# A change to a kernel

A Trainium2 kernel in raw Bass. Each change is traced through the code before it is run; then its result is given, and at the end why.

## The inputs

From the reference program:

~~~python
kernel_name = 'mk_gnn_ffn_d1_gnn_r8_6b59af'
~~~

The reference program's inputs, by name, type and shape:

~~~text
x: float32 [1250, 512]
src: int32 [20000]
dst: int32 [20000]
L0_gnn_Wq: float32 [512, 2048]
L0_gnn_bq: float32 [2048]
L0_gnn_Wk: float32 [512, 2048]
L0_gnn_bk: float32 [2048]
L0_gnn_Wv: float32 [512, 2048]
L0_gnn_bv: float32 [2048]
L0_gnn_Wskip: float32 [512, 2048]
L0_gnn_bskip: float32 [2048]
L0_gnn_Wlin: float32 [2048, 512]
L0_gnn_blin: float32 [512]
L0_gnn_gamma: float32 [512]
L0_gnn_beta: float32 [512]
L0_ffn_and_w1: float32 [160, 160]
L0_ffn_and_b1: float32 [160]
L0_ffn_and_w2: float32 [160, 160]
L0_ffn_and_b2: float32 [160]
L0_ffn_or_w1: float32 [160, 160]
L0_ffn_or_b1: float32 [160]
L0_ffn_or_w2: float32 [160, 160]
L0_ffn_or_b2: float32 [160]
L0_ffn_xor_w1: float32 [160, 160]
L0_ffn_xor_b1: float32 [160]
L0_ffn_xor_w2: float32 [160, 160]
L0_ffn_xor_b2: float32 [160]
~~~

## The kernel

This version passes the check below. Parts that the changes do not touch are left out, as marked.

~~~python
from contextlib import ExitStack
import numpy as np
import concourse.bass as bass
from concourse import mybir
F32 = mybir.dt.float32
F32R = mybir.dt.float32r
BF16 = mybir.dt.bfloat16
# ... lines 8 to 13 stand in the diff
N = 1250
E = 20000
D = 512
H = 4
P = 128
R = 125
NT = N // R
ET = E // R
KC = D // P
# ... lines 23 to 26 left out
SCALE = 1.0 / float(np.sqrt(D))
MASKED = 1.0e30
EPS = 1e-5
BANK = 512
HID = 160
FEAT = 6
ROUND = 12582912.0
# ... lines 34 to 39 stand in the diff
    return range(max(0, share * d - MARGIN), min(ET, share * (d + 1) + MARGIN))
def operands(p):
    h, kind = divmod(p, 3)
    return [5 * h + 2 * kind + i for i in range(2 if kind < K_PROD else 1)]
def graph_layer(nc, x, src, dst, weights, bias_cols, blin, gamma, beta, mlp_w1, mlp_w2, mlp_b2, out):
    mats = nc.dram_tensor("products", [2 * H, P, 2, KC, D], F32).ap()
    with ExitStack() as ctx:
        at = [(nc.sbuf_base + 63) // 64 * 64]
        sizes = {F32: 4, F32R: 4, I32: 4, BF16: 2, F16: 2, U16: 2}
        def put(name, shape, dt):
            t = nc.alloc_sbuf_tensor_at(name, shape, dt, offset=at[0])
            at[0] += (int(np.prod(shape[1:])) * sizes[dt] + 31) // 32 * 32
            return t
# ... lines 53 to 59 stand in the diff
        g0 = put("g0", [P, H, KC], F32)
        u_parts = put("u_parts", [P, KC, 2, H], F32R)
        u_full = put("u_full", [P, H, KC], F32)
# ... lines 63 to 71 stand in the diff
        nbias = put("nbias", [P, NT], F32)
        zsum = put("zsum", [P, NT], F32)
# ... lines 74 to 84 left out
        small = ones
        arena = at[0]
# ... lines 87 to 97 stand in the diff
        bsum = put("bsum", [P, H], F32)
# ... lines 99 to 110 left out
        maskb = put("maskb", [P, N], BF16)
        prob = [put(f"prob{i}", [P, N], F32) for i in range(2)]
# ... lines 113 to 124 left out
        ps_s = ctx.enter_context(nc.psum_tensor("ps_s", [P, 3 * BANK], F32))
        ps_t = ctx.enter_context(nc.psum_tensor("ps_t", [P, 2, BANK], F32))
        ps_o = ctx.enter_context(nc.psum_tensor("ps_o", [P, BANK], F32))
        ps_r = ctx.enter_context(nc.psum_tensor("ps_r", [P, 2, BANK], F32))
        wbank = [ps_t[:, 0, :], ps_t[:, 1, :], ps_o[:, :], ps_r[:, 0, :]]
        ps_brow = ps_r[0:4, 1, :]
# ... lines 131 to 137 stand in the diff
                                                   [sem(f"out_done{i}") for i in range(3)])
        ids_ready, consts_ready = sem("ids_ready"), sem("consts_ready")
        hi_ready, split_ready = sem("hi_ready"), sem("split_ready")
# ... lines 141 to 147 stand in the diff
        pool_step = sem("pool_step")
        bias_parts, u_ready, cd_done, cd_ready, total_done, total_ready = (
            sem("bias_parts"), sem("u_ready"), sem("cd_done"), sem("cd_ready"), sem("total_done"),
            sem("total_ready"))
        brow_done, brow_saved, bcast_done, bcast_saved = (sem("brow_done"), sem("brow_saved"),
                                                          sem("bcast_done"), sem("bcast_saved"))
        skip_done, skip_free = sem("skip_done"), sem("skip_free")
        again_ready, again_used, again_saved = sem("again_ready"), sem("again_used"), sem("again_saved")
        count_final = sem("count_final")
        rot_done, rot_hi, rot_free = sem("rot_done"), sem("rot_hi"), sem("rot_free")
        scores_done, mask_ready, top_ready, shift_ready, nbias_ready, exp_done, prob_ready, zcl_ready = (
            sem("scores_done"), sem("mask_ready"), sem("top_ready"), sem("shift_ready"),
            sem("nbias_ready"), sem("exp_done"), sem("prob_ready"), sem("zcl_ready"))
        zinv_ready = sem("zinv_ready")
        pt_done, pt_hi, pt_free = sem("pt_done"), sem("pt_hi"), sem("pt_free")
        out_ps, acc_ready = sem("out_ps"), sem("acc_ready")
        tail_step = sem("tail_step")
        h_var, h_rstd, h_norm, h_res = sem("h_var"), sem("h_rstd"), sem("h_norm"), sem("h_res")
        z_var, z_rstd, z_norm = sem("z_var"), sem("z_rstd"), sem("z_norm")
        feat_ready, featT_ready, z_final, o_ready = (sem("feat_ready"), sem("featT_ready"), sem("z_final"),
                                                     sem("o_ready"))
# ... lines 169 to 172 left out
        fill = {}
        for last in (False, True):
            c = NT
            for k in range(NT + 6):
                if k % 2 and k < NT - 1:
                    fill[last, "t", k] = c
                    c += 2
                if last and 0 <= k - 5 < NT:
                    fill[last, "hid", k - 5] = c
                    c += 2
# ... lines 183 to 188 stand in the diff
        def _(sp):
# ... lines 190 to 201 left out
            sp.dma_start(gbuf[:].bitcast(F32), mats[0]).then_inc(g_in, 16)
            sp.dma_start(mbuf[:].bitcast(F32), mats[1]).then_inc(m_in, 16)
            for h in range(H - 1):
                sp.wait_ge(rot_done, rot(h, 10))
                sp.dma_start(mbuf[:].bitcast(F32), mats[2 * h + 3]).then_inc(m_in, 16)
                sp.wait_ge(rot_done, rot(h, 18))
                sp.dma_start(gbuf[:].bitcast(F32), mats[2 * h + 2]).then_inc(g_in, 16)
            sp.wait_ge(rot_done, rot(H - 1, 10))
# ... lines 210 to 226 left out
        def _(pool):
# ... lines 228 to 257 left out
            def link(ins):
                steps[0] += 1
                ins.then_inc(pool_step, 1)
                pool.wait_ge(pool_step, steps[0])
            def factors(t, ready):
# ... lines 263 to 266 left out
                nc.gpsimd.tensor_scalar(nmr[0:R, t:t + 1], nmr[0:R, t:t + 1], -1.0, None,
                                        ALU.mult).then_inc(ready, 1)
            pool.wait_ge(tail_in, 80)
            for k in range(2, NT + 5):
                if k - 2 < NT:
# ... lines 272 to 279 left out
                    nc.gpsimd.tensor_tensor(a, a, xres[0:R, :], ALU.add).then_inc(h_res, 1)
# ... lines 281 to 283 left out
                if 0 <= k - 5 < NT:
                    t = k - 5
                    pool.wait_ge(z_final, t + 1)
                    nc.gpsimd.tensor_tensor(xz[t % 3][0:R, :], xz[t % 3][0:R, :], acc[0:R, t, :],
                                            ALU.add).then_inc(o_ready, 1)
        @block.scalar
        def _(act):
            def split_hi(p):
                for n in operands(p):
                    act.wait_ge(stage_in[n % 2], 16 * (n // 2 + 1))
# ... lines 294 to 300 stand in the diff
                if p + 1 < 3 * H:
                    split_hi(p + 1)
                h, kind = divmod(p, 3)
                for i in range(KC):
                    if kind == K_PROD:
                        if h == H - 1:
                            act.wait_ge(prod_free, 4 * p + i + 1)
                            if i == 0:
                                act.wait_ge(prod_out, 64 * H)
                            nc.scalar.activation(prod[0][:, i, :], acc[:, i, :], ACT.Copy).then_inc(prod_hi, 1)
                        continue
                    act.wait_ge(prod_done, 4 * p + i + 1)
# ... lines 313 to 322 stand in the diff
                        nc.scalar.activation(xT[0][:, :, R * t:R * t + R],
# ... lines 324 to 330 stand in the diff
                act.wait_ge(rot_done, r + 1)
                if kind == "y":
                    nc.scalar.activation(y[0:R, 0, a, :], ps_r[0:R, local % 2, :], ACT.Copy).then_inc(rot_hi, 1)
                    return
                g, half, head = a
                for j in range(2):
                    c = 2 * half + j
# ... lines 338 to 345 stand in the diff
                                         ps_t[0:R, (3 * d + j) % 2, 0:w * R].rearrange("p (k r) -> p k r", k=w),
                                         ACT.Copy).then_inc(pt_hi, 1)
            def tail(k):
                if 0 <= k - 2 < NT:
                    t = k - 2
                    act.wait_ge(h_rstd, t + 1)
                    normed(acc[0:R, t, :], t, h_norm)
                if 0 <= k - 3 < NT:
                    t = k - 3
                    act.wait_ge(z_rstd, t + 1)
                    if t >= 3:
                        act.wait_ge(out_done[t % 3], 16 * (t // 3))
                    normed(xz[t % 3][0:R, :], t, z_norm)
            def normed(dst, t, ready):
                nc.scalar.activation(dst, acc[0:R, t, :], ACT.Identity, scale=rstd[0:R, t:t + 1],
                                     bias=nmr[0:R, t:t + 1]).then_inc(ready, 1)
            act.wait_ge(uv_free, H)
            for half in range(2):
                rotating_hi(0, half - 2, "t", (0, half, 0))
            act.wait_ge(count_final, 1)
            mask(0, 0)
            for h in range(H):
# ... lines 368 to 394 stand in the diff
            def link(ins):
                steps[0] += 1
                ins.then_inc(dve_step, 1)
                dve.wait_ge(dve_step, steps[0])
# ... lines 399 to 404 left out
            def onehots(d, some):
                for t in some:
# ... lines 407 to 414 stand in the diff
            def save_product(p):
                h, kind = divmod(p, 3)
                for i in range(KC):
                    dve.wait_ge(prod_done, 4 * p + i + 1)
                    if kind == K_PROD:
# ... lines 420 to 422 left out
                        else:
                            ins = nc.vector.tensor_tensor(a, wbank[i], a, ALU.add)
                        ins.then_inc(prod_free, 1)
                        continue
                    dve.wait_ge(prod_hi, 4 * (2 * h + kind) + i + 1)
                    ins = nc.vector.tensor_tensor(prod[1][:, i, :], wbank[i], prod[0][:, i, :].bitcast(F32),
                                                  ALU.subtract)
# ... lines 430 to 436 stand in the diff
                link(nc.vector.tensor_copy(bpart[:, :, 2 * b], bcol[:, b, :]))
                link(nc.vector.tensor_tensor(bpart[:, :, 2 * b + 1], bcol[:, b, :],
                                             bpart[:, :, 2 * b].bitcast(F32), ALU.subtract))
# ... lines 440 to 445 stand in the diff
                    split_lo(p + 1)
                if p == 1:
                    dve.wait_ge(ln_rstd, 1)
                    for t in range(NT):
                        nc.vector.tensor_scalar(acc[0:R, t, :], acc[0:R, t, :], mv[0:R, t, 0:1],
                                                rstd[0:R, t:t + 1], ALU.subtract, ALU.mult).then_inc(xn_ready, 1)
                if kind == G_PROD:
# ... lines 453 to 463 stand in the diff
                        nc.vector.bn_stats(stats[0:R, t, :], acc[0:R, t, :]).then_inc(dve_step, 1)
# ... lines 465 to 476 left out
            for i in range(KC):
                dve.wait_ge(prod_hi, 8 * H + i + 1)
                nc.vector.tensor_tensor(prod[1][:, i, :], acc[:, i, :], prod[0][:, i, :].bitcast(F32),
                                        ALU.subtract).then_inc(ksplit_ready, 1)
            uf = u_full[:].rearrange("p h k -> p k h")
            dve.wait_ge(uv_free, H)
# ... lines 483 to 488 left out
            link(nc.vector.tensor_copy(cconst[0:R, :], ps_cc))
            link(nc.vector.tensor_reduce(cd[0:R], ps_cd, AX_X, ALU.add))
# ... lines 491 to 512 stand in the diff
            nc.vector.tensor_copy(vrow_bc[0:R, :], ps_t[0:R, 0, :]).then_inc(bcast_saved, 1)
            nc.vector.tensor_tensor(srow_bc[0:R, :], ps_t[0:R, 1, :], srow_bc[0:R, :],
                                    ALU.add).then_inc(bcast_saved, 1)
            dve.wait_ge(bcast_saved, 2)
            dve.wait_ge(count_final, 1)
            for t in range(NT):
                dve.wait_ge(skip_done, t + 1)
                bank = ps_o[0:R, :] if t % 2 == 0 else ps_r[0:R, 0, :]
                nc.vector.scalar_tensor_tensor(out=acc[0:R, t, :], in0=vrow_bc[0:R, :], scalar=has[0:R, t:t + 1],
                                               in1=bank, op0=ALU.mult, op1=ALU.add).then_inc(skip_free, 1)
                dve.wait_ge(skip_free, t + 1)
# ... lines 524 to 530 stand in the diff
                                            y[0:R, 0, a, :].bitcast(F32), ALU.subtract).then_inc(rot_free, 1)
                    return
                g, half, head = a
                for j in range(2):
                    c = 2 * half + j
                    ins = nc.vector.scalar_tensor_tensor(
                        out=tT[g % 2][:, 1, c, :], in0=ps_r[:, local % 2, GC * j:GC * j + GC],
# ... lines 538 to 545 stand in the diff
                                            ps_t[0:R, (3 * d + j) % 2, 0:w * R].rearrange("p (k r) -> p k r", k=w),
                                            pT[d % 2][0:R, 0, a:a + w, :].bitcast(F32),
                                            ALU.subtract).then_inc(pt_free, 1)
            def add_out(h, d):
                n = NT * h + d
                dve.wait_ge(out_ps, n + 1)
                dve.wait_ge(zinv_ready, n + 1)
                nc.vector.scalar_tensor_tensor(out=acc[0:R, d, :], in0=ps_o[0:R, :], scalar=zinv[0:R, d:d + 1],
                                               in1=acc[0:R, d, :], op0=ALU.mult, op1=ALU.add).then_inc(acc_ready, 1)
# ... lines 555 to 590 left out
            def feat_copy(t):
                local = fill[True, "feat", t]
# ... lines 593 to 595 left out
            def results(t):
                z = xz[t % 3]
                local = fill[True, "hid", t]
# ... lines 599 to 606 left out
                ins = nc.vector.tensor_tensor(s_y, s_y, b2_bc[0:R, :].unsqueeze(1).broadcast_to([R, 2, 3]),
# ... lines 608 to 626 left out
                nc.vector.tensor_tensor(o, o, hot, ALU.add).then_inc(z_final, 1)
            def tail(k):
                if 0 <= k - 2 < NT:
                    dve.wait_ge(acc_ready, NT * H + k - 1)
                    moments(k - 2, acc[0:R, k - 2, :], h_var)
                if 0 <= k - 3 < NT:
                    dve.wait_ge(h_res, k - 2)
                    moments(k - 3, acc[0:R, k - 3, :], z_var)
                if 0 <= k - 4 < NT:
                    features(k - 4)
                    feat_copy(k - 4)
            for half in range(2):
                rotating_lo(0, half - 2, "t", (0, half, 0))
            for h in range(H):
                last = h == H - 1
                for t in range(NT):
                    rotating_lo(h, t, "y", t)
                if last:
# ... lines 645 to 650 stand in the diff
                        nc.vector.tensor_tensor_reduce(prob[d % 2][0:R, :], ps_s[0:R, 0:N], maskb[0:R, :], 1.0,
                                                       -0.1 * MASKED, ALU.subtract, ALU.max,
                                                       top[0:R, d:d + 1]).then_inc(top_ready, 1)
                        dve.wait_ge(top_ready, n + 1)
                        nc.vector.tensor_tensor(shift[0:R, d:d + 1], top[0:R, d:d + 1], cd[0:R, d, h:h + 1],
                                                ALU.add).then_inc(shift_ready, 1)
# ... lines 657 to 676 stand in the diff
                                                ALU.max).then_inc(zcl_ready, 1)
                        dve.wait_ge(zcl_ready, n + 1)
                        nc.vector.reciprocal(zinv[0:R, d:d + 1], zcl[0:R, d:d + 1]).then_inc(zinv_ready, 1)
                    if last and 0 <= d - 5 < NT:
# ... lines 681 to 686 stand in the diff
        def _(pe):
# ... lines 688 to 691 left out
            def product(p):
                h, kind = divmod(p, 3)
# ... lines 694 to 696 left out
                for i in range(KC):
                    if p:
                        pe.wait_ge(prod_free, 4 * (p - 1) + i + 1)
# ... lines 700 to 702 left out
                    cols = slice(P * i, P * i + P)
                    for k in range(KC):
                        if h == 0 and kind != G_PROD and k == KC - 1:
                            for kk in range(KC):
                                for s in range(2):
                                    nc.tensor.matmul(o[:, P * kk:P * kk + P], left[s][:, kk, cols], ident_r[:],
                                                     start=False, stop=False)
                        ins = mm3(o, [left[s][:, k, cols] for s in range(2)], [right[s][:, k, :] for s in range(2)],
# ... lines 711 to 720 stand in the diff
                                    for s in range(2):
# ... lines 722 to 737 left out
                        ins.then_inc(brow_done, 1)
# ... lines 739 to 761 stand in the diff
                            pe.wait_ge(prod_free, 4 + t + 1)
# ... lines 763 to 765 left out
                        for k in range(KC):
# ... lines 767 to 773 stand in the diff
                    for s in range(2):
                        nc.tensor.matmul(ps_s[0:R, 8 * t:8 * t + 8], xT[s][:, k, R * t:R * t + R],
# ... lines 776 to 789 stand in the diff
                for k in range(KC):
# ... lines 791 to 799 stand in the diff
                        pe.wait_ge(again_saved, d)
                    def step(t, start, stop):
                        pe.wait_ge(again_ready, ET * d + t + 1)
                        for c, w in COLS:
                            ins = nc.tensor.matmul(ps_s[0:R, c:c + w], onehot_dst[0][0:R, :],
                                                   onehot_src[0][0:R, c:c + w], start=start, stop=stop)
                        ins.then_inc(again_used, 1)
                    step(0, True, False)
# ... lines 808 to 813 stand in the diff
                    pe.wait_ge(rot_free, r - 1)
                for j in range(2):
                    c = 2 * half + j
                    for k in range(KC):
                        ins = mm3(ps_r[:, local % 2, GC * j:GC * j + GC],
# ... lines 819 to 842 stand in the diff
                                                  prob[d % 2][0:R, R * (a + k):R * (a + k) + R], ident[0:R, 0:R])
# ... lines 844 to 854 stand in the diff
            pe.wait_ge(g_in, 16)
            pe.wait_ge(skip_free, NT)
            pe.wait_ge(brow_saved, 1)
            for half in range(2):
                score_side(0, half - 2, half, 0, 0)
# ... lines 860 to 862 left out
            for h in range(H):
                last = h == H - 1
                pe.wait_ge(m_in, 16 * (h + 1))
                for t in range(NT):
                    r = rot(h, t)
                    pe.wait_ge(rot_free, r - 1)
                    for k in range(KC):
# ... lines 870 to 883 stand in the diff
                            local = fill[True, "hid", t] + r
                            pe.wait_ge(rot_free, rot(h, local) - 1)
                            if r == 0:
                                pe.wait_ge(tail_in, 80)
                                pe.wait_ge(rot_free, rot(h, fill[True, "feat", t]) + 1)
                            nc.tensor.matmul(ps_r[0:R, local % 2, 0:3 * HID], featT[:, r, :], w1_sb[:],
# ... lines 890 to 895 stand in the diff
                        pe.wait_ge(rot_free, rot(h, local) - 1)
                        pe.wait_ge(feat_ready, t + 1)
                        for r in range(2):
                            ins = nc.tensor.transpose(ps_r[0:FEAT, local % 2, R * r:R * r + R],
# ... lines 900 to 912 stand in the diff
    import concourse.bacc as _bacc
# ... lines 914 to 948 left out
~~~

## The check

Each version is built for the chip and then run in the instruction-level simulator with its race detector on. The run must end, and the outputs must be finite and agree with the reference within bounds. A version can fail by a data race, a semaphore race, a deadlock, NaN or inf, wrong values, a read of memory that it has not written, or a refusal by the build. The simulator fills memory that was never written with NaN and refuses most reads of bytes that still belong to an earlier tile.

## Change 1, to the kernel above

~~~diff
--- before.py
+++ after.py
@@ -8,6 +8,7 @@
 F16 = mybir.dt.float16
 I32 = mybir.dt.int32
 U16 = mybir.dt.uint16
+U8 = mybir.dt.uint8
 ALU = mybir.AluOpType
 ACT = mybir.ActivationFunctionType
 AX_X = mybir.AxisListType.X
@@ -34,6 +35,8 @@
 LO_HI_OUT = 80
 G_PROD, M_PROD, K_PROD = range(3)
 COLS = [(0, 512), (512, 512), (1024, N - 1024)]
+PLANES = 3
+NP = -(-N // PLANES)
 PT_GROUPS = [(0, 4), (4, 4), (8, 2)]
 def window(d):
     share = ET // NT
@@ -53,7 +56,7 @@
         def sem(name):
             return ctx.enter_context(nc.semaphore(name))
         xT = [put(f"xT_{s}", [P, KC, N], F32R) for s in ("hi", "lo")]
-        count = put("count", [P, NT, N], U16)
+        count = put("count", [P, NT, PLANES * NP + 1], U16)
         acc = put("acc", [P, NT, D], F32)
         ident = put("ident", [P, P], F32)
         ident_r = put("ident_r", [P, P], F32R)
@@ -63,9 +66,11 @@
         cd = put("cd", [P, NT, H], F32)
         cconst = put("cconst", [P, H], F32)
         rowsum = put("rowsum", [P, NT], F32)
+        planesum = put("planesum", [P, NT, PLANES + 1], F32)
         has = put("has", [P, NT], F32)
         total = put("total", [1, 1], F32)
         total_i = put("total_i", [1, 1], I32)
+        bytesum = put("bytesum", [1, PLANES + 1], F32)
         ones = put("ones", [P, P], F32)
         top = put("top", [P, NT], F32)
         shift = put("shift", [P, NT], F32)
@@ -87,11 +92,14 @@
         opnd = [[put(f"opnd{i}_{s}", [P, KC, D], F32R) for s in ("hi", "lo")] for i in range(4)]
         stage = [put(f"stage{i}", [P, KC, D], F32) for i in range(2)]
         prod = [put(f"prod_{s}", [P, KC, D], F32R) for s in ("hi", "lo")]
-        onehot_src = [put(f"onehot_src{i}", [P, N], BF16) for i in range(4)]
+        onehot_src = [put(f"onehot_src{i}", [P, N if i == 0 else NP + 1], BF16) for i in range(4)]
         onehot_dst = [put(f"onehot_dst{i}", [P, R], BF16) for i in range(4)]
         node_id = put("node_id", [P, N], F16)
         edge_i = put("edge_i", [P, 2, ET], I32)
         edge_f = put("edge_f", [P, 2, ET], F32)
+        edge_p = put("edge_p", [P, 2, ET], F32)
+        plane = [put(f"plane{i}", [P, ET], F32) for i in range(2)]
+        packed = put("packed", [P, NP + 1], I32)
         bcol = put("bcol", [P, 4, H * KC], F32)
         bpart = put("bpart", [P, H * KC, 8], F32R)
         bprod = put("bprod", [P, H * KC], F32)
@@ -131,7 +139,7 @@
         ps_uv = ps_s[:, 2 * BANK + 256:2 * BANK + 272].rearrange("p (a b) -> p a b", b=2)
         ps_cd = ps_s[0:R, 0:NT * 2 * H].rearrange("p (t s h) -> p t h s", s=2, h=H)
         ps_cc = ps_s[0:R, NT * 2 * H:NT * 2 * H + H]
-        ps_total = ps_s[0:1, BANK:BANK + NT]
+        ps_total = ps_s[0:1, BANK:BANK + NT * (PLANES + 1)]
         x_in, edges_in, bias_in, tail_in = sem("x_in"), sem("edges_in"), sem("bias_in"), sem("tail_in")
         stage_in = [sem("stage_in0"), sem("stage_in1")]
         prod_out, g_in, m_in, xres_in, out_done = (sem("prod_out"), sem("g_in"), sem("m_in"), sem("xres_in"),
@@ -141,7 +149,8 @@
         prod_done, prod_hi, prod_free = sem("prod_done"), sem("prod_hi"), sem("prod_free")
         ksplit_ready = sem("ksplit_ready")
         uv_done, uv_free = sem("uv_done"), sem("uv_free")
-        onehot_ready, onehot_used, count_saved = sem("onehot_ready"), sem("onehot_used"), sem("count_saved")
+        onehot_ready, onehot_used, packed_ready, count_saved = (sem("onehot_ready"), sem("onehot_used"),
+                                                                sem("packed_ready"), sem("count_saved"))
         ln_var, ln_rstd, xn_ready = sem("ln_var"), sem("ln_rstd"), sem("xn_ready")
         xt_done, xt_hi, xt_free = sem("xt_done"), sem("xt_hi"), sem("xt_free")
         dve_step = sem("dve_step")
@@ -183,6 +192,12 @@
                 if last and 0 <= k - 4 < NT:
                     fill[last, "feat", k - 4] = c
                     c += 1
+        def side_fills(last, k):
+            if k % 2 and k < NT - 1:
+                return [(fill[last, "t", k] + half, k // 2 + 1, half) for half in range(2)]
+            if not last and k in (NT, NT + 1):
+                return [(8 + k, 0, k - NT)]
+            return []
         def rot(h, local):
             return 2 + 20 * h + local
         @block.sync
@@ -294,7 +309,19 @@
                     if n >= 4:
                         act.wait_ge(prod_done, 4 * last_use(n - 4) + 4)
                     nc.scalar.activation(opnd[n % 4][0][:], stage[n % 2][:], ACT.Copy).then_inc(hi_ready, 1)
+            def save_counts(d):
+                act.wait_ge(onehot_used, sum(len(window(t)) for t in range(d + 1)))
+                if d:
+                    act.wait_ge(count_saved, (PLANES + 1) * d)
+                nc.scalar.activation(packed[0:R, 0:NP], ps_s[0:R, 0:NP], ACT.Copy).then_inc(packed_ready, 1)
+                act.wait_ge(packed_ready, d + 1)
+                planes = packed[0:R, 0:NP].bitcast(U8).rearrange("p (n b) -> p b n", b=4)
+                for b in range(PLANES + 1):
+                    to = count[0:R, d, NP * b:NP * b + NP] if b < PLANES else onehot_src[0][0:R, NP + 1:2 * NP + 1]
+                    nc.scalar.activation(to, planes[:, b, :], ACT.Copy,
+                                         accum_out=planesum[0:R, d, b:b + 1]).then_inc(count_saved, 1)
             split_hi(0)
+            save_counts(0)
             act.wait_ge(consts_ready, 1)
             nc.scalar.activation(ident_r[:], ident[:], ACT.Copy).then_inc(consts_ready, 1)
             for p in range(3 * H):
@@ -313,10 +340,8 @@
                     if i == 0 and p:
                         act.wait_ge(prod_out, 32 * (2 * h + kind))
                     nc.scalar.activation(prod[0][:, i, :], wbank[i], ACT.Copy).then_inc(prod_hi, 1)
-                if p < NT:
-                    act.wait_ge(onehot_used, sum(len(window(d)) for d in range(p + 1)))
-                    nc.scalar.activation(count[0:R, p, :], ps_s[0:R, 0:N], ACT.Copy,
-                                         accum_out=rowsum[0:R, p:p + 1]).then_inc(count_saved, 1)
+                if p + 1 < NT:
+                    save_counts(p + 1)
                 if p == 1:
                     for t in range(NT):
                         act.wait_ge(xt_done, t + 1)
@@ -324,7 +349,7 @@
                                              wbank[t % 4][:, 0:KC * R].rearrange("p (k r) -> p k r", k=KC),
                                              ACT.Copy).then_inc(xt_hi, 1)
             def mask(n, d):
-                nc.scalar.activation(maskb[0:R, :], count[0:R, d, :], ACT.Relu, scale=-MASKED,
+                nc.scalar.activation(maskb[0:R, :], count[0:R, d, 0:N], ACT.Relu, scale=-MASKED,
                                      bias=big[0:R, 0:1]).then_inc(mask_ready, 1)
             def rotating_hi(h, local, kind, a):
                 r = rot(h, local)
@@ -338,8 +363,9 @@
                     ins = nc.scalar.activation(tT[g % 2][:, 0, c, :], ps_r[:, local % 2, GC * j:GC * j + GC],
                                                ACT.Identity, bias=g0[:, head, c:c + 1])
                 ins.then_inc(rot_hi, 1)
-            def pt_high(h, d):
-                for j, (a, w) in enumerate(PT_GROUPS):
+            def pt_high(h, d, groups):
+                for j in groups:
+                    a, w = PT_GROUPS[j]
                     m = 3 * (NT * h + d) + j
                     act.wait_ge(pt_done, m + 1)
                     nc.scalar.activation(pT[d % 2][0:R, 0, a:a + w, :],
@@ -368,27 +394,23 @@
                 last = h == H - 1
                 for t in range(NT):
                     rotating_hi(h, t, "y", t)
-                for d in range(NT):
+                for d in range(NT + 5 if last else NT + 2):
                     n = NT * h + d
-                    act.wait_ge(nbias_ready, n + 1)
-                    nc.scalar.activation(prob[d % 2][0:R, :], prob[d % 2][0:R, :], ACT.Exp, scale=SCALE,
-                                         bias=nbias[0:R, d:d + 1]).then_inc(exp_done, 1)
-                    if not (last and d == NT - 1):
-                        act.wait_ge(top_ready, n + 1)
-                        mask(n + 1, (d + 1) % NT)
-                    if d % 2 and d < NT - 1:
-                        for half in range(2):
-                            rotating_hi(h, fill[last, "t", d] + half, "t", (d // 2 + 1, half, h))
-                    if d:
-                        pt_high(h, d - 1)
+                    if 0 <= d - 2 < NT:
+                        pt_high(h, d - 2, [2])
+                    if d < NT:
+                        act.wait_ge(nbias_ready, n + 1)
+                        nc.scalar.activation(prob[d % 2][0:R, :], prob[d % 2][0:R, :], ACT.Exp, scale=SCALE,
+                                             bias=nbias[0:R, d:d + 1]).then_inc(exp_done, 1)
+                        if not (last and d == NT - 1):
+                            act.wait_ge(top_ready, n + 1)
+                            mask(n + 1, (d + 1) % NT)
+                    for local, g, half in side_fills(last, d):
+                        rotating_hi(h, local, "t", (g, half, h if g else h + 1))
+                    if 0 <= d - 1 < NT:
+                        pt_high(h, d - 1, [0, 1])
                     if last:
                         tail(d)
-                pt_high(h, NT - 1)
-                if not last:
-                    for half in range(2):
-                        rotating_hi(h, 18 + half, "t", (0, half, h + 1))
-            for k in range(NT, NT + 4):
-                tail(k)
         @block.vector
         def _(dve):
             steps = [0]
@@ -407,8 +429,9 @@
                     i = made[0]
                     if i >= 4:
                         dve.wait_ge(onehot_used, i - 3)
-                    nc.vector.tensor_scalar(onehot_src[i % 4][0:R, :], node_id[0:R, :], edge_f[0:R, 0, t:t + 1],
-                                            None, ALU.is_equal)
+                    nc.vector.tensor_scalar(onehot_src[i % 4][0:R, 0:NP], node_id[0:R, 0:NP],
+                                            edge_p[0:R, 0, t:t + 1], edge_p[0:R, 1, t:t + 1],
+                                            ALU.is_equal, ALU.mult)
                     nc.vector.tensor_scalar(onehot_dst[i % 4][0:R, :], node_id[0:R, R * d:R * d + R],
                                             edge_f[0:R, 1, t:t + 1], None, ALU.is_equal).then_inc(onehot_ready, 1)
                     made[0] += 1
@@ -430,7 +453,18 @@
                     ins.then_inc(prod_free, 1)
             dve.wait_ge(edges_in, 32)
             link(nc.vector.tensor_copy(edge_f[0:R], edge_i[0:R]))
+            source = edge_f[0:R, 0, :]
+            for i in range(2):
+                link(nc.vector.tensor_scalar(plane[i][0:R, :], source, float(NP * (i + 1)), None, ALU.is_ge))
+            link(nc.vector.scalar_tensor_tensor(out=edge_p[0:R, 0, :], in0=plane[0][0:R, :], scalar=-float(NP),
+                                                in1=source, op0=ALU.mult, op1=ALU.add))
+            link(nc.vector.scalar_tensor_tensor(out=edge_p[0:R, 0, :], in0=plane[1][0:R, :], scalar=-float(NP),
+                                                in1=edge_p[0:R, 0, :], op0=ALU.mult, op1=ALU.add))
+            link(nc.vector.tensor_scalar(edge_p[0:R, 1, :], plane[0][0:R, :], 255.0, 1.0, ALU.mult, ALU.add))
+            link(nc.vector.scalar_tensor_tensor(out=edge_p[0:R, 1, :], in0=plane[1][0:R, :], scalar=65280.0,
+                                                in1=edge_p[0:R, 1, :], op0=ALU.mult, op1=ALU.add))
             dve.wait_ge(ids_ready, 1)
+            onehots(0, window(0)[0:12])
             split_lo(0)
             dve.wait_ge(bias_in, 32)
             for b in range(4):
@@ -440,6 +474,7 @@
             link(nc.vector.tensor_tensor(bprod[:], bcol[:, 0, :], bcol[:, 1, :], ALU.mult))
             nc.vector.tensor_reduce(bsum[:], bprod[:].rearrange("p (h k) -> p h k", h=H), AX_X,
                                     ALU.add).then_inc(bias_parts, 1)
+            onehots(0, window(0)[12:])
             for p in range(3 * H):
                 h, kind = divmod(p, 3)
                 if p + 1 < 3 * H:
@@ -453,11 +488,11 @@
                     dve.wait_ge(uv_done, h + 1)
                     nc.vector.tensor_reduce(u_full[:, h, :], ps_uv[:, 0:KC, :], AX_X, ALU.add)
                     nc.vector.tensor_reduce(g0[:, h, :], ps_uv[:, KC:2 * KC, :], AX_X, ALU.add).then_inc(uv_free, 1)
-                if p < NT:
-                    onehots(p, window(p)[0:4])
+                if p + 1 < NT:
+                    onehots(p + 1, window(p + 1)[0:4])
                 save_product(p)
-                if p < NT:
-                    onehots(p, window(p)[4:])
+                if p + 1 < NT:
+                    onehots(p + 1, window(p + 1)[4:])
                 if p == 0:
                     dve.wait_ge(x_in, 16)
                     for t in range(NT):
@@ -491,22 +526,30 @@
             nc.vector.tensor_tensor(cd[0:R], cd[0:R], cconst[0:R, :].unsqueeze(1).broadcast_to([R, NT, H]),
                                     ALU.add).then_inc(cd_ready, 1)
             dve.wait_ge(total_done, 1)
-            link(nc.vector.tensor_reduce(total[:], ps_total, AX_X, ALU.add))
+            link(nc.vector.tensor_reduce(bytesum[:], ps_total.rearrange("p (t b) -> p b t", b=PLANES + 1), AX_X,
+                                         ALU.add))
+            link(nc.vector.tensor_scalar(bytesum[:, PLANES:], bytesum[:, PLANES:], 1.0e6, None, ALU.mult))
+            link(nc.vector.tensor_reduce(total[:], bytesum[:], AX_X, ALU.add))
+            link(nc.vector.tensor_scalar(total[:], total[:], float(E), None, ALU.not_equal))
             nc.vector.tensor_copy(total_i[:], total[:]).then_inc(total_ready, 1)
+            link(nc.vector.tensor_reduce(rowsum[0:R, :], planesum[0:R, :, 0:PLANES], AX_X, ALU.add))
             dve.wait_ge(total_ready, 1)
-            counted = dve.value_load(total_i[0:1, 0:1], min_val=0, max_val=E)
-            with dve.If(counted < E):
+            missed = dve.value_load(total_i[0:1, 0:1], min_val=0, max_val=1)
+            with dve.If(missed > 0):
                 for d in range(NT):
-                    with dve.Fori(0, ET) as t:
-                        dve.wait_ge(again_used, ET * d + t)
+                    def rows_again(t):
                         nc.vector.tensor_scalar(onehot_src[0][0:R, :], node_id[0:R, :],
                                                 edge_f[0:R, 0, bass.ds(t, 1)], None, ALU.is_equal)
                         nc.vector.tensor_scalar(onehot_dst[0][0:R, :], node_id[0:R, R * d:R * d + R],
                                                 edge_f[0:R, 1, bass.ds(t, 1)], None,
                                                 ALU.is_equal).then_inc(again_ready, 1)
+                    rows_again(0)
+                    with dve.Fori(1, ET) as t:
+                        dve.wait_ge(again_used, ET * d + t)
+                        rows_again(t)
                     dve.wait_ge(again_used, ET * (d + 1))
                     nc.vector.tensor_reduce(rowsum[0:R, d:d + 1], ps_s[0:R, 0:N], AX_X, ALU.add)
-                    nc.vector.tensor_copy(count[0:R, d, :], ps_s[0:R, 0:N]).then_inc(again_saved, 1)
+                    nc.vector.tensor_copy(count[0:R, d, 0:N], ps_s[0:R, 0:N]).then_inc(again_saved, 1)
                 dve.wait_ge(again_saved, NT)
             nc.vector.tensor_scalar(has[0:R, :], rowsum[0:R, :], 0.0, None, ALU.is_gt).then_inc(count_final, 1)
             dve.wait_ge(bcast_done, 1)
@@ -524,7 +567,7 @@
                 nc.vector.tensor_tensor(acc[0:R, t, :], acc[0:R, t, :], srow_bc[0:R, :],
                                         ALU.add).then_inc(acc_ready, 1)
             def rotating_lo(h, local, kind, a):
-                highs = local if kind == "y" or local < 0 or h < H - 1 else NT + 2 * (a[0] - 1) + a[1]
+                highs = local if kind == "y" or h < H - 1 else NT + 2 * (a[0] - 1) + a[1]
                 dve.wait_ge(rot_hi, rot(h, highs) + 1)
                 if kind == "y":
                     nc.vector.tensor_tensor(y[0:R, 1, a, :], ps_r[0:R, local % 2, :],
@@ -538,8 +581,9 @@
                         scalar=g0[:, head, c:c + 1], in1=tT[g % 2][:, 0, c, :].bitcast(F32),
                         op0=ALU.add, op1=ALU.subtract)
                 ins.then_inc(rot_free, 1)
-            def pt_low(h, d):
-                for j, (a, w) in enumerate(PT_GROUPS):
+            def pt_low(h, d, groups):
+                for j in groups:
+                    a, w = PT_GROUPS[j]
                     m = 3 * (NT * h + d) + j
                     dve.wait_ge(pt_hi, m + 1)
                     nc.vector.tensor_tensor(pT[d % 2][0:R, 1, a:a + w, :],
@@ -645,6 +689,8 @@
                     dve.wait_ge(tail_in, 80)
                 for d in range(NT + 6 if last else NT + 2):
                     n = NT * h + d
+                    if 0 <= d - 2 < NT:
+                        pt_low(h, d - 2, [2])
                     if d < NT:
                         dve.wait_ge(scores_done, n + 1)
                         dve.wait_ge(mask_ready, n + 1)
@@ -657,20 +703,12 @@
                         dve.wait_ge(shift_ready, n + 1)
                         nc.vector.tensor_scalar(nbias[0:R, d:d + 1], cd[0:R, d, h:h + 1], shift[0:R, d:d + 1],
                                                 SCALE, ALU.subtract, ALU.mult).then_inc(nbias_ready, 1)
-                    if d % 2 and d < NT - 1:
-                        for half in range(2):
-                            rotating_lo(h, fill[last, "t", d] + half, "t", (d // 2 + 1, half, h))
-                    if 1 <= d <= NT:
-                        pt_low(h, d - 1)
-                    if d == NT and not last:
-                        add_out(h, d - 2)
-                        for half in range(2):
-                            rotating_lo(h, 18 + half, "t", (0, half, h + 1))
-                        continue
+                    for local, g, half in side_fills(last, d):
+                        rotating_lo(h, local, "t", (g, half, h if g else h + 1))
                     if d < NT:
                         dve.wait_ge(exp_done, n + 1)
                         nc.vector.tensor_tensor_reduce(prob[d % 2][0:R, :], prob[d % 2][0:R, :],
-                                                       count[0:R, d, :], 1.0, 0.0, ALU.mult, ALU.add,
+                                                       count[0:R, d, 0:N], 1.0, 0.0, ALU.mult, ALU.add,
                                                        zsum[0:R, d:d + 1]).then_inc(prob_ready, 1)
                         dve.wait_ge(prob_ready, n + 1)
                         nc.vector.tensor_scalar(zcl[0:R, d:d + 1], zsum[0:R, d:d + 1], 1.0e-30, None,
@@ -681,6 +719,8 @@
                         results(d - 5)
                     if 2 <= d < NT + 2:
                         add_out(h, d - 2)
+                    if 0 <= d - 1 < NT:
+                        pt_low(h, d - 1, [0, 1])
                     if last:
                         tail(d)
         @block.tensor
@@ -711,10 +751,9 @@
                                   k == 0, k == KC - 1)
                     ins.then_inc(prod_done, 1)
                     if kind == G_PROD and i == 0:
+                        pe.wait_ge(bias_parts, 1)
                         if h:
-                            pe.wait_ge(count_saved, p)
-                        else:
-                            pe.wait_ge(bias_parts, 1)
+                            pe.wait_ge(uv_free, h)
                         for a, (w, b) in enumerate(((left, 1), (right, 0))):
                             for c in range(KC):
                                 for k in range(KC):
@@ -739,23 +778,20 @@
             used = [0]
             def count_tile(d):
                 if d:
-                    pe.wait_ge(count_saved, d)
-                if d % 3 == 0:
-                    pe.wait_ge(uv_free, d // 3 + 1)
+                    pe.wait_ge(packed_ready, d)
                 for t in window(d):
                     i = used[0]
                     pe.wait_ge(onehot_ready, i + 1)
-                    for c, w in COLS:
-                        ins = nc.tensor.matmul(ps_s[0:R, c:c + w], onehot_dst[i % 4][0:R, :],
-                                               onehot_src[i % 4][0:R, c:c + w], start=(t == window(d)[0]),
-                                               stop=(t == window(d)[-1]))
-                    ins.then_inc(onehot_used, 1)
+                    nc.tensor.matmul(ps_s[0:R, 0:NP], onehot_dst[i % 4][0:R, :], onehot_src[i % 4][0:R, 0:NP],
+                                     start=(t == window(d)[0]),
+                                     stop=(t == window(d)[-1])).then_inc(onehot_used, 1)
                     used[0] += 1
+            count_tile(0)
             pe.wait_ge(consts_ready, 6)
             for p in range(3 * H):
                 product(p)
-                if p < NT:
-                    count_tile(p)
+                if p + 1 < NT:
+                    count_tile(p + 1)
                 if p == 1:
                     for t in range(NT):
                         if t < 4:
@@ -767,7 +803,6 @@
                             ins = nc.tensor.transpose(wbank[t % 4][:, R * k:R * k + R],
                                                       acc[0:R, t, P * k:P * k + P], ident[0:R, 0:R])
                         ins.then_inc(xt_done, 1)
-            pe.wait_ge(count_saved, NT)
             pe.wait_ge(u_ready, 1)
             for t in range(NT):
                 for k in range(KC):
@@ -776,14 +811,14 @@
                                          u_parts[:, k, :, :].rearrange("p s h -> p (s h)"),
                                          start=(k == 0 and s == 0), stop=(k == KC - 1 and s == 1))
             nc.tensor.matmul(ps_cc, ones[:, 0:R], bsum[:], start=True, stop=True).then_inc(cd_done, 1)
-            nc.tensor.matmul(ps_total, ones[0:R, 0:1], rowsum[0:R, :], start=True, stop=True).then_inc(total_done, 1)
+            pe.wait_ge(count_saved, (PLANES + 1) * NT)
+            nc.tensor.matmul(ps_total, ones[0:R, 0:1], planesum[0:R].rearrange("p t b -> p (t b)"), start=True,
+                             stop=True).then_inc(total_done, 1)
             pe.wait_ge(brow_saved, 1)
             pe.wait_ge(prod_free, 12 * H - 2)
             nc.tensor.matmul(ps_t[0:R, 0, :], sel[:, 0, :], rows[:], start=True, stop=True)
             nc.tensor.matmul(ps_t[0:R, 1, :], sel[:, 1, :], rows[:], start=True, stop=True).then_inc(bcast_done, 1)
-            pe.wait_ge(prod_free, 12 * H)
-            pe.wait_ge(ksplit_ready, KC)
-            for t in range(NT):
+            def skip_tile(t):
                 if t >= 2:
                     pe.wait_ge(skip_free, t - 1)
                 o = ps_o[0:R, :] if t % 2 == 0 else ps_r[0:R, 0, :]
@@ -791,9 +826,13 @@
                     ins = mm3(o, [xT[s][:, k, R * t:R * t + R] for s in range(2)], [prod[s][:, k, :] for s in range(2)],
                               k == 0, k == KC - 1)
                 ins.then_inc(skip_done, 1)
+            pe.wait_ge(prod_free, 12 * H)
+            pe.wait_ge(ksplit_ready, KC)
+            for t in range(2):
+                skip_tile(t)
             pe.wait_ge(total_ready, 1)
-            counted = pe.value_load(total_i[0:1, 0:1], min_val=0, max_val=E)
-            with pe.If(counted < E):
+            missed = pe.value_load(total_i[0:1, 0:1], min_val=0, max_val=1)
+            with pe.If(missed > 0):
                 pe.wait_ge(cd_ready, 1)
                 for d in range(NT):
                     if d:
@@ -808,6 +847,8 @@
                     with pe.Fori(1, ET - 1) as t:
                         step(t, False, False)
                     step(ET - 1, False, True)
+            for t in range(2, NT):
+                skip_tile(t)
             def score_side(h, local, half, g, ready):
                 r = rot(h, local)
                 if r >= 2:
@@ -819,24 +860,27 @@
                                   [gbuf[:, s, k, P * c:P * c + P] for s in range(2)],
                                   [xT[s][:, k, GC * g:GC * g + GC] for s in range(2)], k == 0, k == KC - 1)
                 ins.then_inc(rot_done, 1)
-            def scores(h, d):
+            def scores(h, d, cols):
                 n = NT * h + d
-                pe.wait_ge(top_ready, n)
-                if d % 2 == 0:
-                    pe.wait_ge(rot_free, rot(h, t_fill(h, d) + 2))
+                if cols[0] == 0:
+                    pe.wait_ge(top_ready, n)
+                    if d % 2 == 0:
+                        pe.wait_ge(rot_free, rot(h, t_fill(h, d) + 2))
                 g = d // GT
-                for c, w in COLS:
+                for c, w in [COLS[i] for i in cols]:
                     for k in range(KC):
                         ins = mm3(ps_s[0:R, c:c + w],
                                   [tT[g % 2][:, s, k, R * (d % 2):R * (d % 2) + R] for s in range(2)],
                                   [xT[s][:, k, c:c + w] for s in range(2)], k == 0, k == KC - 1)
-                ins.then_inc(scores_done, 1)
+                if cols[-1] == len(COLS) - 1:
+                    ins.then_inc(scores_done, 1)
             def t_fill(h, d):
                 return fill[h == H - 1, "t", d - 1] if d else -2
-            def transposes(h, d):
+            def transposes(h, d, groups):
                 n = NT * h + d
                 pe.wait_ge(prob_ready, n + 1)
-                for j, (a, w) in enumerate(PT_GROUPS):
+                for j in groups:
+                    a, w = PT_GROUPS[j]
                     pe.wait_ge(pt_free, 3 * n + (1 if j == 2 else 0))
                     for k in range(w):
                         ins = nc.tensor.transpose(ps_t[0:R, (3 * d + j) % 2, R * k:R * k + R],
@@ -844,11 +888,13 @@
                     ins.then_inc(pt_done, 1)
             def outputs(h, d):
                 n = NT * h + d
-                pe.wait_ge(pt_free, 3 * n + 3)
+                pe.wait_ge(pt_free, 3 * n + 2)
                 pe.wait_ge(acc_ready, NT + n)
                 if d == 0:
                     pe.wait_ge(rot_free, rot(h, NT))
                 for t in range(NT):
+                    if t == PT_GROUPS[2][0]:
+                        pe.wait_ge(pt_free, 3 * n + 3)
                     ins = mm3(ps_o[0:R, :], [pT[d % 2][0:R, s, t, :] for s in range(2)],
                               [y[0:R, s, t, :] for s in range(2)], t == 0, t == NT - 1)
                 ins.then_inc(out_ps, 1)
@@ -870,14 +916,20 @@
                         ins = mm3(ps_r[0:R, t % 2, :], [xT[s][:, k, R * t:R * t + R] for s in range(2)],
                                   [mbuf[:, s, k, :] for s in range(2)], k == 0, k == KC - 1)
                     ins.then_inc(rot_done, 1)
-                for d in range(NT + 6 if last else NT):
+                for d in range(NT + 6 if last else NT + 2):
                     if d < NT:
-                        scores(h, d)
-                    if d % 2 and d < NT - 1:
-                        for half in range(2):
-                            score_side(h, fill[last, "t", d] + half, half, d // 2 + 1, 0)
-                    if 1 <= d <= NT:
-                        transposes(h, d - 1)
+                        scores(h, d, [0])
+                    if not last and d == NT + 1:
+                        score_side(h, 19, 1, 0, 0)
+                    if 0 <= d - 2 < NT:
+                        transposes(h, d - 2, [2])
+                    if d < NT:
+                        scores(h, d, [1, 2])
+                    if d != NT + 1:
+                        for local, g, half in side_fills(last, d):
+                            if g == 0:
+                                pe.wait_ge(g_in, 16 * (h + 2))
+                            score_side(h, local, half, g, 0)
                     if last and 0 <= d - 5 < NT:
                         t = d - 5
                         for r in range(2):
@@ -890,6 +942,8 @@
                                              start=True, stop=True).then_inc(rot_done, 1)
                     if 2 <= d < NT + 2:
                         outputs(h, d - 2)
+                    if 0 <= d - 1 < NT:
+                        transposes(h, d - 1, [0, 1])
                     if last and 0 <= d - 4 < NT:
                         t = d - 4
                         local = fill[True, "feat", t]
@@ -900,13 +954,6 @@
                                                       small[0:R, 72 + FEAT * r:72 + FEAT * r + FEAT],
                                                       ident[0:R, 0:R])
                         ins.then_inc(rot_done, 1)
-                if not last:
-                    transposes(h, NT - 1)
-                    outputs(h, NT - 2)
-                    pe.wait_ge(g_in, 16 * (h + 2))
-                    for half in range(2):
-                        score_side(h, 18 + half, half, 0, 0)
-                    outputs(h, NT - 1)
 _INS = ["x", "src", "dst", "Wq", "Wk", "Wv", "Wlin", "Wskip", "biases", "blin", "gamma", "beta", "mlp_w1",
         "mlp_w2", "mlp_b2"]
 def kernel(**inputs):
~~~

### Trace

**Step 1. The diff in order.**
- `U8`, `PLANES = 3`, `NP = 417` are added. `count` becomes 1252 wide; `planesum`, `bytesum`, `edge_p`, `plane`, `packed` are new; `onehot_src[1..3]` shrink to 418 columns.
- `ps_total` widens to 40 columns of bank 1 of `ps_s`. Semaphore `packed_ready` is new; `count_saved` now rises 4 per tile.
- `side_fills` replaces inline fill loops and adds locals 18 and 19 at k = 10 and 11.
- ACT: `save_counts`, `pt_high` by groups, one merged loop.
- DVE: plane arithmetic, onehots one tile earlier, a miss flag, `pt_low` by groups.
- PE: counting in bank 0 only, `count_tile(0)` first, changed waits, `skip_tile` split round the recount, `scores`/`transposes` split, tail folded into the loop.

**Step 2. Is the packing exact?** `edge_p[.,0]` is src − 417·(src≥417) − 417·(src≥834); src 1249 gives 415, below 417. `edge_p[.,1]` is 1, 1+255 = 256, or 256+65280 = 65536, all exact in BF16. `node_id` in F16 is exact to 2048. The sum stays below 2^24 while each byte is under 256, so FP32 PSUM and the I32 copy are exact. Byte b lands in `count[.., 417b : 417b+417]`; the last ends at 1251 ≤ 1252, and readers take `0:N`. The link after each plane instruction orders the DVE chain.

**Step 3. Who writes the new buffers, and does the scratch output collide?** The byte 3 target is `onehot_src[0][0:R, 418:835]`, inside 1250 columns; the DVE writes `0:NP`, so the bytes are disjoint. `packed` is rewritten only after `act.wait_ge(count_saved, 4d)`, and read after `act.wait_ge(packed_ready, d + 1)`. All 40 `planesum` columns are written before PE reads them, by `pe.wait_ge(count_saved, (PLANES + 1) * NT)`. DVE reads `planesum` after `total_done`, which carries that order on.

**Step 4. PSUM banks while counting.** The count uses `ps_s[0:R, 0:417]`, 1668 bytes, bank 0. `ps_uv` sits at 2·BANK+256, bank 2. So the dropped `count_saved, p` wait before uv no longer guards shared bytes, and `uv_free, h` guards the DVE read of the previous head. The next tile's first matmul waits `packed_ready, d`, after ACT's only PSUM read.

The dropped `count_saved, NT` before `ps_cd` (bank 0): could ACT still be reading tile 9? ACT does `save_counts(9)` at p = 8 and waits on its own `packed_ready` 10 there. `u_ready` comes after DVE waits `prod_hi` 36, which ACT issues at p = 11. Ordered.

**Step 5. Startup deadlock?** ACT: `split_hi(0)`, then `save_counts(0)` waits all of window 0. DVE: 12 onehots, `split_lo(0)`, biases, the remaining onehots. PE runs `count_tile(0)` before `consts_ready`, so slots free. `split_lo(0)` needs only `split_hi(0)`, already issued. `ident_r` follows on ACT, and PE then goes on. The left-out lines of this part cannot be judged.

Middle trip p = 1: PE product(1), `count_tile(2)` needing `packed_ready` 2, which ACT gave in iteration 0. DVE makes onehots(2) around `save_product(1)`, and ACT copies the products before `save_counts(2)`. Last: p = 8 makes tile 9. No cycle.

**Step 6. The miss flag.** `ps_total` viewed as [1,4,10] reduces into `bytesum` [1,4]; column 3 is multiplied by 1e6; the sum compared with 20000 gives 0 or 1. A carry between planes changes the sum, so the recount would run. `rowsum` is reduced from planes 0 to 2 before the If, and `has` reads it after. In the recount `rows_again(0)` then t = 1..159 waits `ET*d + t`, matching one `again_used` per step; the first write for d > 0 follows `ET*(d+1)` of the prior tile.

**Step 7. Early skip tiles.** `skip_tile(0)` and `(1)` write `ps_o` and `ps_r[:,0]` after `prod_free` 48; the recount touches only `ps_s`. DVE drains them after `count_final`; tile 2 comes after the If on PE and waits `skip_free` 1. No cycle.

**Step 8. Group 2 transposes delayed to d+2: is `prob[d%2]` overwritten first?** DVE at trip d+2 begins with `pt_low(h, d, [2])`, which waits `pt_hi`, which waits `pt_done` of group 2. Only then does it write `prob`. Across heads: d = 11 handles tile 9 before the next head writes `prob[1]`.

The `ps_t` slot is m%2. Group 0 waits 3n (needs 3n−1), group 1 waits 3n (exact), group 2 waits 3n+1 (exact). `pT[d%2]` is rewritten after `pt_done` of transposes(d,[0,1]), issued after outputs(d−1), so outputs(d−2) has finished; the Trainium skill states that matmuls complete in program order.

**Step 9. A cycle in the attention loop?** Trip d: PE scores [0] needs `top_ready` n, from DVE trip d−1. Transposes(d−2,[2]) needs `pt_free` 3(n−2)+1, from the end of DVE trip d−1. ACT and DVE take that group first. Scores [1,2] raise `scores_done`; DVE gives nbias, ACT does exp and mask, both take the fills. Outputs(d−2) starts at `pt_free` +2 and waits +3 before t = 8, which DVE gave at trip start. `add_out(d-2)` follows, then transposes(d−1,[0,1]) with `pt_free` 3(n−1), already met. ACT and DVE take these last. It closes.

Trip 0 skips negative tiles. Trip 10, not last: PE fills local 18 after `g_in`, outputs(8), transposes(9,[0,1]). Trip 11: local 19, transposes(9,[2]), outputs(9). ACT and DVE run the same locals; local 19 waits for `rot_free` through local 17.

**Step 10. `gbuf`, `tT` and the last head.** SP loads the next `gbuf` after `rot_done` rot(h,18), that is, after local 17. Local 18 writes `tT[0]`, last read by scores(9), earlier on PE. For the last head, fill order per k is t, hid, feat; PE and DVE keep it. `highs` without `local < 0` is safe because negative locals occur only with h = 0. ACT trips to 14 cover tail k ≤ 12.

**Step 11. Legality and space.** The U8 view has a 4-byte step inside the row; the matmul's 417 columns fit a bank. Two pointer scalars share F32. Persistent growth is about 230 bytes and the first-phase arena shrinks by some 700; the second-phase layout is left out, so the total cannot be formed. Hidden overlays under a shifted arena remain a small doubt.

**Step 12. Weighing.** No fault stands. The riskiest new access is the late group 2 read of `prob[d % 2]`, closed by `pt_low(h, d - 2, [2])` at the head of the DVE trip. Residual risks are an SBUF refusal and a hidden wait on the rescaled `count_saved`. The forecast is a pass.

Verdict before the run: it passes the check (chance of passing: 84 in 100).

### Result

The version passed the check.

## Why change 1 passed

A near version failed with a data race:

~~~text
RaceCondition: Single-core race (core 0)
READ(rowsum_60) without proper synchronization with prior op WRITE(rowsum_60) which is DVE instruction #541, but this READ is only synchronized with DVE instructions through #540.
Prior Instruction I-2318 : DVE TensorReduce out=[dt.float32@rowsum_60_set:[[10, 125], [1, 10]]] in=[dt.float32@planesum_61_set:[[40, 125], [4, 10], [1, 3]]] op=AluOpType.add axis=AxisListType.X 
[cut]
~~~

From that version to this one (the hunks that bear on the fault; 4 others are left out):

~~~diff
--- before.py
+++ after.py
@@ -533,11 +533,10 @@
             link(nc.vector.tensor_scalar(total[:], total[:], float(E), None, ALU.not_equal))
             nc.vector.tensor_copy(total_i[:], total[:]).then_inc(total_ready, 1)
-            nc.vector.tensor_reduce(rowsum[0:R, :], planesum[0:R, :, 0:PLANES], AX_X, ALU.add)
+            link(nc.vector.tensor_reduce(rowsum[0:R, :], planesum[0:R, :, 0:PLANES], AX_X, ALU.add))
             dve.wait_ge(total_ready, 1)
             missed = dve.value_load(total_i[0:1, 0:1], min_val=0, max_val=1)
             with dve.If(missed > 0):
                 for d in range(NT):
-                    with dve.Fori(0, ET) as t:
-                        dve.wait_ge(again_used, ET * d + t)
+                    def rows_again(t):
                         nc.vector.tensor_scalar(onehot_src[0][0:R, :], node_id[0:R, :],
                                                 edge_f[0:R, 0, bass.ds(t, 1)], None, ALU.is_equal)
~~~

The easiest place to break is `rowsum`. DVE now writes it itself, after the `tensor_copy` that raises `total_ready`, and reads it again for `has`. In the passing version the reduce stands in `link(...)`: it increments `dve_step`, and DVE waits for that count before going on.

The near version has the bare `tensor_reduce`. The wait after it, `dve.wait_ge(total_ready, 1)`, covers only the copy before it. The message fits: the write is DVE #541, the TensorReduce from `planesum_61_set`, and the read is synchronized only through #540, likely that copy. The reader is cut off; it is likely the `tensor_scalar` into `has`, the printed code's one reader of `rowsum`.

The deciding rule comes from the message and the Trainium skill's VectorE page: program order and the DRAIN do not make a same-engine read after write safe, and a semaphore does. By that page the bare form could read stale values on a chip too (not run). Before the change ACT wrote `rowsum`, and the waits on `count_saved` and then `total_done` carried the order to DVE. Inside the recount branch, `dve.wait_ge(again_saved, NT)` follows the later reduces.

The trace in hindsight. Step 6 met the deciding place but only said "`has` reads it after"; it never quoted the `link` that orders the pair. Step 12 named the `prob` read as riskiest instead.

Step 4's "ACT's only PSUM read" is too wide: ACT also reads `wbank[i]`; the `packed` copy is its only read of the count in bank 0. Its "no longer guards shared bytes" is also loose: the old count ended at column 1250 and `ps_uv` begins at 1280, so the two shared bank 2 but never any bytes. The numbers recount correctly.

Step 4's place for `u_ready`, step 5's needs of `split_lo(0)` and step 10's `tT[0]` (the value of `GT`) rest on left-out lines. The pass settles step 11's space doubt and step 12's doubt over a hidden `count_saved` wait, for the build and simulator.

To carry over. When a change moves a buffer's writer onto the engine that reads it, check that a semaphore raised by that write or by a later compute instruction of that engine, not by the instruction before it, is waited on before the read, or that an explicit drain stands between them.
